# A change to a kernel

A Trainium2 kernel in Tile. Each change is traced through the code before it is run; then its result is given, and at the end why.

## The inputs

The reference program's inputs, by name, type and shape:

~~~text
x: float32 [16, 1024, 256]
adj: float32 [16, 1024, 1024]
L0_gnn_W_w: float32 [256, 256]
L0_gnn_W_b: float32 [256]
L0_gnn_a_w: float32 [512]
L0_gnn_a_b: float32 [1]
L1_gnn_weight: float32 [256, 256]
L1_gnn_bias: float32 [256]
L2_gnn_W_ioux: float32 [512, 256]
L2_gnn_b_ioux: float32 [512]
L2_gnn_W_iouh: float32 [512, 256]
L2_gnn_b_iouh: float32 [512]
L2_gnn_W_coux: float32 [256, 256]
L2_gnn_b_coux: float32 [256]
L2_gnn_W_couh: float32 [256, 256]
L2_gnn_b_couh: float32 [256]
L3_gnn_epsilon: float32 []
L3_gnn_W1: float32 [256, 1024]
L3_gnn_b1: float32 [1024]
L3_gnn_rms_weight: float32 [1024]
L3_gnn_W2: float32 [1024, 256]
L3_gnn_b2: float32 [256]
~~~

## The kernel

This version passes the check below. Parts that the changes do not touch are left out, as marked.

~~~python
from collections import deque
from contextlib import ExitStack
import concourse.bass as bass
import concourse.tile as tile
from concourse import mybir
from concourse.masks import make_identity
from concourse._compat import with_exitstack
F32 = mybir.dt.float32
AF = mybir.ActivationFunctionType
ALU = mybir.AluOpType
AX = mybir.AxisListType
PSUM = bass.MemoryType.PSUM
DRAM = bass.MemoryType.DRAM
P = 128
B, N, D, H = 16, 1024, 256, 1024
NT = N // P
DC = D // P
HC = H // P
S = 16
NS = P // S
# ... lines 21 to 27 stand in the diff
def bcast_row(ap, n):
    return bass.AP(tensor=ap.tensor, offset=ap.offset, ap=[[0, P], [1, n]])
@with_exitstack
def gnn_stack(ctx: ExitStack, tc: tile.TileContext, a: dict, out: bass.AP):
    nc = tc.nc
    const = ctx.enter_context(tc.tile_pool(name="const", bufs=1))
    dram = ctx.enter_context(tc.tile_pool(name="dram", bufs=1, space=DRAM))
    ident = const.tile([P, P], F32, name="ident")
    make_identity(nc, ident)
    ones = const.tile([P, P], F32, name="ones")
    nc.vector.memset(ones, 1.0)
    mhalf = const.tile([P, 1], F32, name="mhalf")
    nc.vector.memset(mhalf, -0.5)
    x2_d = dram.tile([B, N, D], F32, name="x2_d")
# ... lines 42 to 48 stand in the diff
        t = pool.tile(shape, F32, name=name + "_v")
        if mul == 1.0:
            nc.vector.tensor_scalar(t, src, eps, None, op0=ALU.add)
# ... lines 52 to 56 left out
    def ln_relu(small, big, x):
        mv = small.tile([P, NT, 2], F32, name="mv")
# ... lines 59 to 62 left out
        rs = inv_sqrt(small, mv[:, :, 1], LN_EPS, [P, NT], "rs")
        h = big.tile([P, NT, D], F32, name="h", bufs=2)
        for t in range(NT):
            nc.vector.tensor_scalar(h[:, t], x[:, t], mv[:, t, 0:1], rs[:, t : t + 1],
                                    op0=ALU.subtract, op1=ALU.mult)
            nc.scalar.activation(h[:, t], h[:, t], AF.Relu)
# ... lines 69 to 103 stand in the diff
            wp = st.enter_context(tc.tile_pool(name="w01", bufs=1))
            big = st.enter_context(tc.tile_pool(name="big01", bufs=1))
            small = st.enter_context(tc.tile_pool(name="small01", bufs=2))
            psum = st.enter_context(tc.tile_pool(name="psum01", bufs=2, space=PSUM))
            w0 = wp.tile([P, DC, D], F32, name="w0")
            nc.sync.dma_start(w0, a["W_wT"].rearrange("(c p) e -> p c e", p=P))
            w1 = wp.tile([P, DC, D], F32, name="w1")
            nc.sync.dma_start(w1, a["weight"].rearrange("(c p) e -> p c e", p=P))
            vec = {}
# ... lines 113 to 119 stand in the diff
                nc.sync.dma_start(we[:, :, D], a["W_b"].rearrange("(c p) -> p c", p=P))
                nc.sync.dma_start(a2, a["a_w"][D:].rearrange("(c p) -> p c", p=P))
            pv = psum.tile([P, D + 1], F32, name="pmm")
# ... lines 123 to 133 left out
                mv = small.tile([P, NT, 2], F32, name="mv")
# ... lines 135 to 140 left out
            def normed(x, scale, mv, name, bufs):
                shift = small.tile([P, NT], F32, name="shift")
                nc.vector.scalar_tensor_tensor(shift, mv[:, :, 0], -1.0, scale, op0=ALU.mult, op1=ALU.mult)
                h = big.tile([P, NT, D], F32, name=name, bufs=bufs)
                for t in range(NT):
                    nc.scalar.activation(h[:, t], x[:, t], AF.Relu, bias=shift[:, t : t + 1], scale=scale[:, t : t + 1])
                return h
            def sums(at, h, ag):
# ... lines 149 to 155 stand in the diff
                    else:
                        nc.vector.tensor_copy(ag[:, c, n0 : n0 + 512], pa)
                return [lambda n0=n0, c=c: part(n0, c) for n0 in (0, 512) for c in range(DC)]
            at, x, q, g, h1, h2, dis = {}, {}, {}, {}, {}, {}, {}
# ... lines 160 to 168 stand in the diff
                q[b] = big.tile([P, NT, D], F32, name="q")
# ... lines 170 to 176 stand in the diff
                g[b] = gs[b % 2]
                nc.scalar.activation(g[b][:, :, 0], f, AF.Exp, bias=v[:, D : D + 1])
                yield
                rg = small.tile([P, NT], F32, name="rg")
# ... lines 181 to 183 left out
                yield
            def layer_0(b, between):
                ds = big.tile([P, N], F32, name="ds")
                for n0 in (0, 512):
# ... lines 188 to 194 stand in the diff
                for part in sums(at[b], q[b], ag):
                    part()
                    if between:
                        between.pop(0)()
# ... lines 199 to 211 left out
                dis[b] = inv_sqrt(small, deg, DEG_EPS, [P, NT], "dis")
                zero = small.tile([P, NT], F32, name="zero")
                nc.vector.tensor_scalar(zero, deg, 0.0, None, op0=ALU.is_equal)
                safe = small.tile([P, NT], F32, name="safe")
# ... lines 216 to 229 stand in the diff
                h1[b] = normed(x[b], rd, mv, "h1", 2)
                for t in range(NT):
                    nc.gpsimd.tensor_tensor(x[b][:, t], x[b][:, t], vec["bias"], ALU.add)
            def layer_1(b, between):
# ... lines 234 to 238 left out
                for nt in range(NT):
                    po = psum.tile([P, D], F32, name="pmm")
                    for c in range(DC):
                        nc.tensor.matmul(po, ag[:, c, nt * P : (nt + 1) * P], w1[:, c], start=c == 0, stop=c == DC - 1)
                    nc.vector.scalar_tensor_tensor(x[b][:, nt], po, dis[b][:, nt : nt + 1], x[b][:, nt],
# ... lines 244 to 301 stand in the diff
                    part()
    def layer_2():
        with ExitStack() as st:
            wp = st.enter_context(tc.tile_pool(name="w2", bufs=1))
            psum = st.enter_context(tc.tile_pool(name="psum2", bufs=1, space=PSUM))
# ... lines 307 to 324 left out
            own = wp.tile([P, GB], F32, name="own")
            nc.vector.tensor_reduce(own, ident.rearrange("p (b j) -> p b j", b=GB), AX.X, ALU.add)
            before = wp.tile([P, GB, S], F32, name="before")
            nc.gpsimd.affine_select(out=before.rearrange("p b i -> p (b i)"), in_=ones, compare_op=ALU.is_gt, fill=0.0,
                                    base=0, pattern=[[1, P]], channel_multiplier=-1)
# ... lines 330 to 350 stand in the diff
                            if b == 0:
# ... lines 352 to 390 stand in the diff
                        ao, hr = loaded[b0]
                        if b % 2 == 0 and b + 2 < B:
                            load(b + 2)
                        pl = psum.tile([P, DC, n], F32, name="pf", bufs=3)
# ... lines 395 to 450 stand in the diff
                    self.hs = big.tile([P, DC, G2 * GR], F32, name="hs")
                    for c in range(DC):
                        nc.gpsimd.tensor_copy(self.hs[:, c].rearrange("p (b i) -> p b i", b=B),
                                              he[:, c, :, s * S : (s + 1) * S])
                    self.gr = big.tile([P, DC, G2 * GR], F32, name="gr")
                    self.gz = big.tile([P, G2, 2 * D], F32, name="gz")
                    self.tasks = [lambda k=k: self.z(k) for k in range(G2)] + [lambda k=k: self.r(k) for k in range(DC)]
                def r(self, e):
                    pg = psum.tile([P, 2 * D], F32, name="pf", bufs=3)
# ... lines 460 to 465 left out
                    pg = psum.tile([P, 2 * D], F32, name="pf", bufs=3)
# ... lines 467 to 484 left out
                def task(g, c, b4):
                    def run():
                        pf = psum.tile([P, 4, far], F32, name="pf", bufs=3)
                        nc.tensor.matmul(pf, h[:, g, c * P : (c + 1) * P], bd[:, g, b4 : b4 + 4, S : S + far],
                                         start=True, stop=True)
                        to = bxt[:, c, g * GB + b4 : g * GB + b4 + 4, P - far :]
                        return lambda: nc.vector.tensor_add(to, to, pf)
                    return 0.0067 * far, run
# ... lines 493 to 508 left out
            def change(dh, x, ai, fill):
                px = psum.tile([P, DC, G2 * GR], F32, name="pa")
                for g in range(G2):
                    for c in range(DC):
                        nc.tensor.matmul(px[:, c, g * GR : (g + 1) * GR], dh[:, g, c * P : (c + 1) * P], ai[:, g],
                                         start=g == 0 and c == 0, stop=True, skip_group_check=True)
                fill()
                dx = work.tile([P, DC, G2 * GR], F32, name="dx", bufs=1)
                nc.vector.tensor_copy(dx[:, 0], px[:, 0])
                nc.scalar.activation(dx[:, 1], px[:, 1], AF.Copy)
                for c in range(DC):
                    nc.vector.tensor_add(x[:, c], x[:, c], px[:, c])
                return dx
# ... lines 522 to 525 left out
                xr = psum.tile([P, G2, D], F32, name="pa")
# ... lines 527 to 560 left out
            def one_more(x, rx, h, ho, ai, tasks=()):
                tasks = list(tasks)
                def fill():
                    if tasks:
                        late.append(tasks.pop(0)())
                fill()
                dh = work.tile([P, G2, D], F32, name="dh", bufs=1)
# ... lines 568 to 573 left out
                while tasks:
                    fill()
                evict()
# ... lines 577 to 584 stand in the diff
                load_w(wh, "W_iouhT", "W_couhT")
                for task in gx.tasks:
                    task()()
# ... lines 588 to 593 left out
                behind = []
                for t in range(NT):
# ... lines 596 to 609 stand in the diff
                            todo = [(1.72, task) for task in gx_next.tasks[:2]] + [(0.86, task) for task in gx_next.tasks[2:]]
# ... lines 611 to 617 stand in the diff
                                i = max(range(2), key=lambda i: len(lists[i]) / max(sizes[i], 1))
                                todo.append(lists[i].pop(0))
                        total = sum(cost for cost, _ in todo)
                        spent = part = 0.0
                        def fill(weight):
                            nonlocal spent, part
                            part += weight
                            while todo and (part > 0.999 or spent + 0.5 * todo[0][0] < part * total):
# ... lines 626 to 633 stand in the diff
                                nc.vector.tensor_add(to, bxt[:, c, :, s * S : (s + 1) * S],
                                                     near[:, c].rearrange("p (b i) -> p b i", b=B))
                            else:
# ... lines 637 to 665 stand in the diff
                                with tc.For_i(0, n_more[1][s], 1):
                                    one_more(x, rx, h, ho, sub.ai)
                        if in_arms:
                            with more_or_not.Else():
                                for task in in_arms:
                                    late.append(task())
                                    if len(late) > 1:
                                        late.pop(0)()
# ... lines 674 to 682 stand in the diff
                            for c in range(DC):
                                for g in range(G2):
                                    nc.tensor.matmul(near[:, c, g * GR : (g + 1) * GR], h[:, g, c * P : (c + 1) * P],
                                                     sub.bd[:, g, :, :S], start=True, stop=True)
                            behind = far_tasks(bxt, h, sub)
# ... lines 688 to 695 stand in the diff
            wp = st.enter_context(tc.tile_pool(name="w3", bufs=1))
            big = st.enter_context(tc.tile_pool(name="big3", bufs=2))
            small = st.enter_context(tc.tile_pool(name="small3", bufs=2))
            psum = st.enter_context(tc.tile_pool(name="psum3", bufs=2, space=PSUM))
# ... lines 700 to 714 left out
            NH = 512
            at, x, hn, h = {}, {}, {}, {}
            def load(b):
# ... lines 718 to 724 stand in the diff
            def prepare(b):
                for t in range(NT):
                    nc.gpsimd.tensor_tensor(at[b][:, t, t * P : (t + 1) * P], at[b][:, t, t * P : (t + 1) * P], eye, ALU.add)
# ... lines 728 to 733 left out
                def part(n0, c):
                    pa = psum.tile([P, NH], F32, name="pa")
                    for mt in range(NT):
                        nc.tensor.matmul(pa, h[b][:, mt, c * P : (c + 1) * P], at[b][:, mt, n0 : n0 + NH],
                                         start=mt == 0, stop=mt == NT - 1)
                    if c == 0:
                        nc.scalar.copy(ag[:, c, n0 : n0 + NH], pa)
                    else:
                        nc.vector.tensor_copy(ag[:, c, n0 : n0 + NH], pa)
# ... lines 743 to 818 left out
def kernel(**inputs):
    import numpy as np
    import concourse.bacc as bacc
# ... lines 822 to 834 stand in the diff
        "a_w": i["L0_gnn_a_w"],
        "weight": i["L1_gnn_weight"],
# ... lines 837 to 863 left out
~~~

## The check

Each version is built for the chip and then run in the instruction-level simulator with its race detector on. The run must end, and the outputs must be finite and agree with the reference within bounds. A version can fail by a data race, a semaphore race, a deadlock, NaN or inf, wrong values, a read of memory that it has not written, or a refusal by the build. The simulator fills memory that was never written with NaN and refuses most reads of bytes that still belong to an earlier tile. Tile gives a tile its slot at its first write; tiles of one tag take their slots in the order in which the code first writes them, while other ready work may be reordered; a deadlock over slots is found when the kernel is built.

## Change 1, to the kernel above

~~~diff
--- before.py
+++ after.py
@@ -21,7 +21,7 @@
 G2 = 2
 GB = B // G2
 GR = GB * S
-K = 3
+KS = (1, 1, 2, 2, 2, 2, 2, 5)
 LN_EPS = 1e-5
 RMS_EPS = 1e-6
 DEG_EPS = 1e-5
@@ -42,7 +42,14 @@
     he_d = dram.tile([B, N, D], F32, name="he_d")
     heT_d = dram.tile([B, P, DC, N], F32, name="heT_d")
     hn_d = dram.tile([B, N, D], F32, name="hn_d")
-    dinv_d = dram.tile([B, N], F32, name="dinv_d")
+    hs_d = [[dram.tile([GB * P, D], F32, name=f"hs{t}_{g}_d") for g in range(G2)] for t in range(NT)]
+    near_d = dram.tile([NT * B * P, P + S], F32, name="near_d")
+    next_d = dram.tile([B, NT - 1, P, P - S], F32, name="next_d")
+    order_d = dram.tile([P, 2, P], mybir.dt.int32, name="order_d")
+    step = const.tile([P, P], F32, name="step")
+    nc.gpsimd.iota(step, pattern=[[1, P]], base=0, channel_multiplier=0, allow_small_or_imprecise_dtypes=True)
+    place = const.tile([P, NT * B], F32, name="place")
+    dinv = const.tile([P, B, NT], F32, name="dinv")
     def rows(ap):
         return ap.rearrange("(t p) d -> p t d", p=P)
     def inv_sqrt(pool, src, eps, shape, name, mul=1.0):
@@ -69,35 +76,88 @@
         return h
     base_d = dram.tile([B, P, DC, P], F32, name="base_d")
     more = [const.tile([1, N // S], mybir.dt.int32, name=f"more{k}") for k in range(2)]
-    def levels(pool, psum):
-        top = pool.tile([P, 2], F32, name="top")
-        for half in range(2):
-            n = GB // 2
-            nz = pool.tile([P, n, S, S], F32, name="nz")
-            nc.sync.dma_start(nz, a["adj_own"].rearrange("q (g b) j i -> (q g) b j i", g=G2)[:, half * n : (half + 1) * n])
+    def orders(pool, psum):
+        def piece(j0):
+            nz = pool.tile([P, S, P], F32, name="ad")
+            for t in range(NT):
+                nc.sync.dma_start(nz[t * B : (t + 1) * B], a["adj"][:, t * P + j0 : t * P + j0 + S, t * P : (t + 1) * P])
+            nc.vector.tensor_scalar(nz[:, :, j0:], nz[:, :, j0:], 0.0, 2.0, op0=ALU.not_equal, op1=ALU.mult)
+            return nz
+        def tile_(name, n=P):
+            return pool.tile([P, n], F32, name="o_" + name)
+        chain = tile_("chain")
+        nc.vector.memset(chain, 1.0)
+        for j0 in range(0, P, S):
+            nz = piece(j0)
+            for j in range(j0, min(j0 + S, P - 1)):
+                nc.vector.scalar_tensor_tensor(chain[:, j + 1 :], nz[:, j - j0, j + 1 :], chain[:, j : j + 1],
+                                               chain[:, j + 1 :], op0=ALU.mult, op1=ALU.max)
             yield
-            nc.vector.tensor_scalar(nz, nz, 0.0, None, op0=ALU.not_equal)
-            lev = pool.tile([P, n, S], F32, name="lev")
-            nc.vector.memset(lev, 1.0)
-            new = pool.tile([P, n, S], F32, name="new")
-            for j in range(S - 1):
-                m = S - 1 - j
-                nc.vector.scalar_tensor_tensor(new[:, :, :m], lev[:, :, j : j + 1].to_broadcast([P, n, m]), 1.0,
-                                               nz[:, :, j, j + 1 :], op0=ALU.add, op1=ALU.mult)
-                nc.vector.tensor_tensor(lev[:, :, j + 1 :], lev[:, :, j + 1 :], new[:, :, :m], ALU.max)
-                if j % 5 == 4:
-                    yield
-            nc.vector.tensor_reduce(top[:, half : half + 1], lev.rearrange("p b i -> p (b i)"), AX.X, ALU.max)
-        nc.vector.tensor_reduce(top[:, :1], top, AX.X, ALU.max)
+        key = tile_("key")
+        nc.vector.tensor_scalar(key, step, 1 / 256, 1.0, op0=ALU.mult, op1=ALU.add)
+        nc.vector.tensor_mul(key, key, chain)
+        junk = tile_("junk")
+        pos = tile_("pos")
+        for i in range(P):
+            nc.vector.scalar_tensor_tensor(junk, key, key[:, i : i + 1], ones, op0=ALU.is_lt, op1=ALU.mult,
+                                           accum_out=pos[:, i : i + 1])
+            if i % 32 == 31:
+                yield
         pt = psum.tile([P, 512], F32, name="pt")
-        nc.tensor.transpose(pt[:1, :P], top[:, :1], ident)
-        both = pool.tile([1, P], F32, name="both")
-        nc.vector.tensor_copy(both, pt[:1, :P])
-        most = pool.tile([1, N // S], F32, name="most")
-        nc.vector.tensor_reduce(most, both.rearrange("o (q g) -> o q g", g=G2), AX.X, ALU.max)
+        nc.tensor.transpose(pt[:, :P], pos, ident)
+        nc.vector.tensor_copy(place, pt[:, :P])
+        yield
+        node = tile_("key")
+        for p in range(P):
+            nc.vector.scalar_tensor_tensor(junk, pos, float(p), step, op0=ALU.is_equal, op1=ALU.mult,
+                                           accum_out=node[:, p : p + 1])
+            if p % 32 == 31:
+                yield
+        first = tile_("first", 2)
+        nc.gpsimd.iota(first[:, :1], pattern=[[0, 1]], base=0, channel_multiplier=P, allow_small_or_imprecise_dtypes=True)
+        of8 = tile_("of8", GB)
+        nc.vector.tensor_reduce(of8, ident.rearrange("p (q r) -> p r q", r=GB), AX.X, ALU.add)
+        nc.vector.scalar_tensor_tensor(junk[:, :GB], step[:, :GB], float(P), of8, op0=ALU.mult, op1=ALU.mult,
+                                       accum_out=first[:, 1:])
         for k in range(2):
-            nc.vector.tensor_scalar(most, most, float(K if k == 0 else 1), 0.0, op0=ALU.subtract, op1=ALU.max)
-            nc.vector.tensor_copy(more[k], most)
+            table = pool.tile([P, P], mybir.dt.int32, name="o_table")
+            nc.vector.tensor_scalar(junk, node, first[:, k : k + 1], None, op0=ALU.add)
+            nc.vector.tensor_copy(table, junk)
+            nc.gpsimd.dma_start(order_d[:, k], table)
+        yield
+        sub = tile_("sub")
+        nc.vector.memset(sub, 0.0)
+        for s in range(1, NS):
+            nc.vector.scalar_tensor_tensor(sub, pos, float(s * S), sub, op0=ALU.is_ge, op1=ALU.add)
+        nc.vector.memset(chain, 1.0)
+        for j0 in range(0, P, S):
+            nz = piece(j0)
+            for j in range(j0, min(j0 + S, P - 1)):
+                row = nz[:, j - j0, j + 1 :]
+                nc.vector.scalar_tensor_tensor(row, sub[:, j + 1 :], sub[:, j : j + 1], row, op0=ALU.is_equal, op1=ALU.mult)
+                nc.vector.scalar_tensor_tensor(chain[:, j + 1 :], row, chain[:, j : j + 1], chain[:, j + 1 :],
+                                               op0=ALU.mult, op1=ALU.max)
+            yield
+        top = tile_("top", NS)
+        for s in range(NS):
+            nc.vector.scalar_tensor_tensor(junk, sub, float(s), chain, op0=ALU.is_equal, op1=ALU.mult)
+            nc.vector.tensor_reduce(top[:, s : s + 1], junk, AX.X, ALU.max)
+        most = pool.tile([1, NS, NT], F32, name="o_most")
+        for s0 in range(0, NS, 4):
+            pt = psum.tile([P, 512], F32, name="pt")
+            for s in range(4):
+                nc.tensor.transpose(pt[:1, s * P : (s + 1) * P], top[:, s0 + s : s0 + s + 1], ident)
+            nc.vector.tensor_reduce(most[:, s0 : s0 + 4].rearrange("o s t -> o (s t)"),
+                                    pt[:1].rearrange("o (q b) -> o q b", b=B), AX.X, ALU.max)
+        need = pool.tile([1, NS, NT], F32, name="o_need")
+        nc.vector.memset(need, 1.0)
+        for k in range(1, S):
+            nc.vector.scalar_tensor_tensor(need, most, 2.0 ** k, need, op0=ALU.is_ge, op1=ALU.add)
+        for k in range(2):
+            left = pool.tile([1, NT, NS], F32, name="o_left")
+            for s in range(NS):
+                nc.vector.tensor_scalar(left[:, :, s], need[:, s], float(KS[s] + k), 0.0, op0=ALU.subtract, op1=ALU.max)
+            nc.vector.tensor_copy(more[k], left.rearrange("o t s -> o (t s)"))
         yield
     def layers_0_1():
         with ExitStack() as st:
@@ -113,7 +173,7 @@
             for name, n in (("W_b", D), ("bias", D)):
                 vec[name] = wp.tile([P, n], F32, name=name + "_sb")
                 nc.sync.dma_start(vec[name], bcast_row(a[name], n))
-            we = wp.tile([P, DC, D + 1], F32, name="we")
+            we = big.tile([P, DC, D + 1], F32, name="ad")
             nc.sync.dma_start(we[:, :, :D], a["W_w"].rearrange("(c p) d -> p c d", p=P))
             a2 = wp.tile([P, DC], F32, name="a2")
             with nc.allow_non_contiguous_dma(reason="two vectors, once"):
@@ -149,7 +209,7 @@
                 def part(n0, c):
                     pa = psum.tile([P, 512], F32, name="pa")
                     for mt in range(NT):
-                        nc.tensor.matmul(pa, h[:, mt, c * P : (c + 1) * P], at[:, mt, n0 : n0 + 512],
+                        nc.tensor.matmul(pa, h[:, mt, c * P : (c + 1) * P], at[n0 // 512][:, mt],
                                          start=mt == 0, stop=mt == NT - 1)
                     if c == 0:
                         nc.scalar.copy(ag[:, c, n0 : n0 + 512], pa)
@@ -160,9 +220,14 @@
             def load(b):
                 x[b] = big.tile([P, NT, D], F32, name="x", bufs=3)
                 nc.sync.dma_start(x[b], rows(a["x"][b]))
-                at[b] = big.tile([P, NT, N], F32, name="at", bufs=3)
-                for t in range(0, NT, 2):
-                    nc.sync.dma_start(at[b][:, t : t + 2], rows(a["adjT"][b])[:, t : t + 2])
+                at[b] = []
+                load_half(b)
+            def load_half(b):
+                n0 = 512 * len(at[b])
+                half = big.tile([P, NT, 512], F32, name="at", bufs=5)
+                for t in range(0, NT, 4):
+                    nc.sync.dma_start(half[:, t : t + 4], rows(a["adjT"][b])[:, t : t + 4, n0 : n0 + 512])
+                at[b].append(half)
             def prepare(b):
                 mv, rs = stats(x[b])
                 yield
@@ -170,7 +235,7 @@
                 f = small.tile([P, NT], F32, name="f")
                 for t in range(NT):
                     nc.vector.tensor_scalar(q[b][:, t], x[b][:, t], mv[:, t, 0:1], 0.0, op0=ALU.subtract, op1=ALU.max)
-                    junk = small.tile([P, D], F32, name="junk")
+                    junk = small.tile([P, D], F32, name="junk", bufs=1)
                     nc.vector.scalar_tensor_tensor(junk, q[b][:, t], rs[:, t : t + 1], v[:, :D],
                                                    op0=ALU.mult, op1=ALU.mult, accum_out=f[:, t : t + 1])
                     nc.gpsimd.tensor_tensor(x[b][:, t], x[b][:, t], vec["W_b"], ALU.add)
@@ -188,7 +253,7 @@
                     pd = psum.tile([P, 512], F32, name="pd")
                     for mt in range(NT):
                         k = mt % 4
-                        nc.tensor.matmul(pd[32 * k : 32 * (k + 1)], g[b][:, mt], at[b][:, mt, n0 : n0 + 512],
+                        nc.tensor.matmul(pd[32 * k : 32 * (k + 1)], g[b][:, mt], at[b][n0 // 512][:, mt],
                                          start=mt < 4, stop=mt >= 4)
                     nc.scalar.copy(ds[:, n0 : n0 + 512], pd)
                 ag = big.tile([P, DC, N], F32, name="ag", bufs=2)
@@ -216,14 +281,8 @@
                 nc.vector.tensor_add(safe, deg, zero)
                 nc.vector.reciprocal(safe, safe)
                 nc.vector.tensor_scalar(zero, zero, -1.0, 1.0, op0=ALU.mult, op1=ALU.add)
-                nc.vector.tensor_mul(safe, safe, zero)
-                return safe
-            def reshape(b, safe):
-                pdt = psum.tile([P, 512], F32, name="pt")
-                nc.tensor.transpose(pdt[:NT, :P], safe, ident)
-                dinv = small.tile([NT, P], F32, name="dinv")
-                nc.vector.tensor_copy(dinv, pdt[:NT, :P])
-                nc.gpsimd.dma_start(dinv_d[b].rearrange("(t p) -> t p", p=P), dinv)
+                nc.vector.tensor_mul(dinv[:, b], safe, zero)
+            def reshape(b):
                 mv, rs = stats(x[b])
                 rd = small.tile([P, NT], F32, name="rd")
                 nc.vector.tensor_mul(rd, rs, dis[b])
@@ -244,58 +303,111 @@
                                                    op0=ALU.mult, op1=ALU.add)
                 nc.gpsimd.dma_start(rows(x2_d[b]), x[b])
                 mv, rs = stats(x[b])
-                h2[b] = normed(x[b], rs, mv, "h2", 1)
+                h2[b] = normed(x[b], rs, mv, "h2", 2)
                 nc.gpsimd.dma_start(rows(he_d[b]), h2[b])
-            def turn(b):
+            def put_in_order(b):
+                ad = big.tile([P, NT, 2 * P], F32, name="ad")
+                nc.sync.dma_start(ad[:, 0, P:], a["adjT"][b, :P, :P])
+                nc.sync.dma_start(ad[:, 1:], bass.AP(tensor=a["adjT"].tensor, offset=a["adjT"].offset + b * N * N + P * N,
+                                                     ap=[[N, P], [P * N + P, NT - 1], [1, 2 * P]]))
+                ab = big.tile([P, NT, P], F32, name="ab")
+                nc.sync.dma_start(ab, rows(a["adj"][b])[:, :, :P])
+                if b not in h2:
+                    h2[b] = big.tile([P, NT, D], F32, name="h2", bufs=2)
+                    nc.sync.dma_start(h2[b], rows(he_d[b]))
+                to = big.tile([P, NT, P], F32, name="to")
+                nc.vector.tensor_tensor(to, step[:, None].to_broadcast([P, NT, P]),
+                                        place.rearrange("i (t b) -> i t b", b=B)[:, :, b : b + 1].to_broadcast([P, NT, P]),
+                                        ALU.is_equal)
+                nc.gpsimd.affine_select(out=ad[:, :, P:], in_=ad[:, :, P:], compare_op=ALU.is_gt, fill=0.0, base=0,
+                                        pattern=[[0, NT], [-1, P]], channel_multiplier=1)
+                nc.gpsimd.affine_select(out=ab[:, 0], in_=ab[:, 0], compare_op=ALU.is_ge, fill=0.0, base=0,
+                                        pattern=[[-1, P]], channel_multiplier=1)
+                nc.gpsimd.tensor_tensor(ad[:, :, P:], ad[:, :, P:], dinv[:, b][:, :, None].to_broadcast([P, NT, P]), ALU.mult)
+                nc.gpsimd.tensor_tensor(ad[:, 1:, :P], ad[:, 1:, :P],
+                                        dinv[:, b, 1:][:, :, None].to_broadcast([P, NT - 1, P]), ALU.mult)
+                yield
                 hT = big.tile([P, DC, N], F32, name="hT")
-                def part(c):
+                for c in range(DC):
                     for t0 in range(0, NT, 4):
                         pt = psum.tile([P, 512], F32, name="pt")
                         for t in range(4):
-                            nc.tensor.transpose(pt[:, t * P : (t + 1) * P], h2[b][:, t0 + t, c * P : (c + 1) * P], ident)
+                            nc.tensor.matmul(pt[:, t * P : (t + 1) * P], h2[b][:, t0 + t, c * P : (c + 1) * P], to[:, t0 + t],
+                                             start=True, stop=True)
                         if c == 0:
                             nc.scalar.copy(hT[:, c, t0 * P : (t0 + 4) * P], pt)
                         else:
                             nc.vector.tensor_copy(hT[:, c, t0 * P : (t0 + 4) * P], pt)
                     if c == DC - 1:
                         nc.gpsimd.dma_start(heT_d[b], hT)
-                def base():
-                    ab = big.tile([P, NT, P], F32, name="ab")
-                    nc.sync.dma_start(ab, rows(a["adj"][b])[:, :, :P])
-                    nc.gpsimd.affine_select(out=ab[:, 0], in_=ab[:, 0], compare_op=ALU.is_ge, fill=0.0, base=0,
-                                            pattern=[[-1, P]], channel_multiplier=1)
-                    dv = small.tile([P, P], F32, name="dv", bufs=1)
-                    nc.sync.dma_start(dv, bcast_row(dinv_d[b, :P], P))
-                    pb = psum.tile([P, DC, P], F32, name="pt")
-                    for c in range(DC):
-                        for j in range(NT):
-                            nc.tensor.matmul(pb[:, c], h2[b][:, j, c * P : (c + 1) * P], ab[:, j],
-                                             start=j == 0, stop=j == NT - 1)
-                    bo = small.tile([P, DC, P], F32, name="bo", bufs=1)
-                    nc.vector.tensor_mul(bo, pb, dv[:, None].to_broadcast([P, DC, P]))
-                    nc.gpsimd.dma_start(base_d[b], bo)
-                return [lambda: part(0), lambda: part(1), base]
-            nothing = lambda: None
-            rounds = levels(big, psum)
+                    yield
+                ao = big.tile([P, NT, 2 * P], F32, name="hT")
+                nc.gpsimd.memset(ao[:, NT - 1, P : P + S], 0.0)
+                for t0 in range(0, NT, 2):
+                    pt = psum.tile([P, 2, 2, P], F32, name="pt")
+                    for t in (t0, t0 + 1):
+                        nc.tensor.matmul(pt[:, t - t0, 0], ad[:, t, P:], to[:, t], start=True, stop=True)
+                        if t + 1 < NT:
+                            nc.tensor.matmul(pt[:, t - t0, 1], ad[:, t + 1, :P], to[:, t + 1], start=True, stop=True)
+                    n = 4 * P if t0 + 2 < NT else 3 * P
+                    got = ao[:, t0 : t0 + 2].rearrange("p t n -> p (t n)")[:, :n]
+                    pt = pt.rearrange("p t k n -> p (t k n)")[:, :n]
+                    if t0 % 4 == 0:
+                        nc.scalar.copy(got, pt)
+                    else:
+                        nc.vector.tensor_copy(got, pt)
+                        yield
+                nc.gpsimd.dma_start(near_d.rearrange("(t b j) n -> b j t n", t=NT, b=B)[b], ao[:, :, : P + S])
+                nc.gpsimd.dma_start(next_d[b].rearrange("t j n -> j t n"), ao[:, : NT - 1, P + S :])
+                pb = psum.tile([P, 512], F32, name="pt")
+                for j in range(NT):
+                    nc.tensor.matmul(pb[:, :D], ab[:, j], h2[b][:, j], start=j == 0, stop=j == NT - 1)
+                bs = small.tile([P, D], F32, name="bo", bufs=1)
+                nc.scalar.activation(bs, pb[:, :D], AF.Copy, scale=dinv[:, b, 0:1])
+                yield
+                pt = psum.tile([P, 512], F32, name="pt")
+                for c in range(DC):
+                    nc.tensor.matmul(pt[:, c * P : (c + 1) * P], bs[:, c * P : (c + 1) * P], to[:, 0], start=True, stop=True)
+                bo = small.tile([P, DC, P], F32, name="bo", bufs=1)
+                nc.vector.tensor_copy(bo, pt[:, :D].rearrange("p (c i) -> p c i", c=DC))
+                nc.gpsimd.dma_start(base_d[b], bo)
+                del h2[b]
+                yield
+            when = {4: (0, 1), 5: (2, 3)}
+            when.update({b + 2: (b,) for b in range(4, B)})
+            parts_of_orders = orders(big, psum)
             load(0)
+            load_half(0)
             for _ in prepare(0):
                 pass
             for i in range(B + 2):
                 if i + 1 < B:
                     load(i + 1)
-                turns = [nothing] + turn(i - 2) if i >= 2 else []
-                if i >= 2:
-                    next(rounds, None)
+                jobs = []
+                for b in when.get(i, ()):
+                    if b < i - 2:
+                        del h2[b]
+                    job = put_in_order(b)
+                    next(job)
+                    jobs += [lambda job=job: next(job)] * 6
+                per = -(-len(jobs) // 4)
+                slots = [jobs[k * per : (k + 1) * per] for k in range(4)]
+                def slot():
+                    for part in slots.pop(0):
+                        part()
+                    next(parts_of_orders, None)
                 if i < B:
-                    safe = layer_0(i, turns)
-                for part in turns:
-                    part()
+                    layer_0(i, [slot] * 4)
+                while slots:
+                    slot()
                 between = []
                 if i < B:
-                    between.append(lambda: reshape(i, safe))
+                    between.append(lambda: reshape(i))
                 if i + 1 < B:
                     rows_of = prepare(i + 1)
                     between += [lambda: next(rows_of)] * 3
+                    second = between[1]
+                    between[1] = lambda: (load_half(i + 1), second())
                 if 1 <= i <= B:
                     layer_1(i - 1, between)
                 for part in between:
@@ -330,21 +442,31 @@
             nc.vector.tensor_mul(before, before, own[:, :, None].to_broadcast([P, GB, S]))
             big = st.enter_context(tc.tile_pool(name="big2", bufs=2))
             work = st.enter_context(tc.tile_pool(name="work2", bufs=2))
-            def base_tasks(t, bxt, dv):
+            def base_tasks(t, bxt):
                 jts = [j for j in range(NT) if j != t - 1]
-                loaded = {}
+                loaded, state = {}, {}
                 def load(b):
                     ab = big.tile([P, NT, P], F32, name="ab")
                     nc.sync.dma_start(ab, rows(a["adj"][b])[:, :, t * P : (t + 1) * P])
                     hb = big.tile([P, NT, D], F32, name="hb")
+                    if t > 2:
+                        nc.sync.dma_start(hb[:, : t - 2], rows(hn_d[b])[:, : t - 2])
                     if t > 1:
-                        nc.sync.dma_start(hb[:, : t - 1], rows(hn_d[b])[:, : t - 1])
+                        nc.sync.dma_start(hb[:, t - 2], hs_d[t - 2][b // GB][b % GB * P : (b % GB + 1) * P])
                     nc.sync.dma_start(hb[:, t:], rows(he_d[b])[:, t:])
                     loaded[b] = ab, hb
                 def mask(b):
                     ab, _ = loaded[b]
                     nc.gpsimd.affine_select(out=ab[:, t], in_=ab[:, t], compare_op=ALU.is_ge, fill=0.0, base=0,
                                             pattern=[[-1, P]], channel_multiplier=1)
+                def summed(b, pb):
+                    if b not in state:
+                        to = big.tile([P, P], F32, name="to")
+                        nc.vector.tensor_scalar(to, step, place[:, t * B + b : t * B + b + 1], None, op0=ALU.is_equal)
+                        state[b] = [to]
+                        bs = big.tile([P, D], F32, name="bs")
+                        nc.scalar.activation(bs, pb, AF.Copy, scale=dinv[:, b, t : t + 1])
+                        state[b].append(bs)
                 def task(b, k, held):
                     def run():
                         if k == 0:
@@ -352,39 +474,46 @@
                                 mask(0)
                             if b + 1 < B:
                                 load(b + 1)
-                            held.append(psum.tile([P, DC, P], F32, name="pf", bufs=3))
+                            held.append(psum.tile([P, D], F32, name="pf", bufs=3))
                         pb = held[0]
                         ab, hb = loaded[b]
-                        todo = [(c, j) for c in range(DC) for j in jts][2 * k : 2 * k + 2]
-                        for c, j in todo:
-                            nc.tensor.matmul(pb[:, c], hb[:, j, c * P : (c + 1) * P], ab[:, j],
-                                             start=j == jts[0], stop=j == jts[-1])
+                        nc.tensor.matmul(pb, ab[:, jts[k]], hb[:, jts[k]], start=k == 0, stop=k == len(jts) - 1)
                         if k == len(jts) - 3 and b + 1 < B:
                             mask(b + 1)
                         if k == len(jts) - 1:
                             del loaded[b]
-                            return lambda: nc.vector.tensor_mul(
-                                bxt[:, :, b], pb, dv[:, b][:, None].to_broadcast([P, DC, P]))
+                            return lambda: summed(b, pb)
+                    return 0.43, run
+                def turn(b, held):
+                    def run():
+                        summed(b, held[0])
+                        to, bs = state.pop(b)
+                        pt = psum.tile([P, DC, P], F32, name="pf", bufs=3)
+                        for c in range(DC):
+                            nc.tensor.matmul(pt[:, c], bs[:, c * P : (c + 1) * P], to, start=True, stop=True)
+                        return lambda: nc.vector.tensor_copy(bxt[:, :, b], pt)
                     return 0.44, run
                 load(0)
-                tasks = deque()
+                tasks, turns = deque(), deque()
                 for b in range(B):
                     held = []
                     for k in range(len(jts)):
                         tasks.append(task(b, k, held))
+                        if k == 1 and turns:
+                            tasks.append(turns.popleft())
+                    turns.append(turn(b, held))
+                tasks.extend(turns)
                 return tasks
-            def last_tasks(t, bxt, dv):
+            def last_tasks(t, bxt):
                 n = P - S
                 loaded = {}
                 def load(b0):
                     ao = big.tile([P, 2, n], F32, name="ao")
-                    nc.sync.dma_start(ao, a["adj"][b0 : b0 + 2, (t - 1) * P : t * P, t * P + S : (t + 1) * P]
-                                      .rearrange("b p i -> p b i"))
+                    nc.sync.dma_start(ao, next_d[b0 : b0 + 2, t - 1].rearrange("b p i -> p b i"))
                     hr = big.tile([P, 2, D], F32, name="hr")
-                    nc.sync.dma_start(hr, hn_d[b0 : b0 + 2, (t - 1) * P : t * P].rearrange("b p d -> p b d"))
+                    nc.sync.dma_start(hr, hs_d[t - 1][b0 // GB][b0 % GB * P : (b0 % GB + 2) * P]
+                                      .rearrange("(b p) d -> p b d", p=P))
                     loaded[b0] = ao, hr
-                def scale(b0):
-                    nc.gpsimd.tensor_tensor(loaded[b0][0], loaded[b0][0], dv[:, b0 : b0 + 2, S:], ALU.mult)
                 def task(b):
                     def run():
                         b0 = b - b % 2
@@ -395,56 +524,48 @@
                         for c in range(DC):
                             nc.tensor.matmul(pl[:, c], hr[:, b - b0, c * P : (c + 1) * P], ao[:, b - b0],
                                              start=True, stop=True)
-                        if b % 2 and b + 1 < B:
-                            scale(b + 1)
                         to = bxt[:, :, b, S:]
                         return lambda: nc.vector.tensor_add(to, to, pl)
                     return 0.4, run
                 load(0)
-                return [task(b) for b in range(B)], lambda: scale(0)
+                return [task(b) for b in range(B)]
             def load_he(t):
                 he = big.tile([P, DC, B, P], F32, name="he")
                 for c in range(DC):
                     nc.sync.dma_start(he[:, c], heT_d[:, :, c, t * P : (t + 1) * P].rearrange("b p i -> p b i"))
                 return he
-            def load_dv(t):
-                dv = big.tile([P, B, P], F32, name="dv")
-                nc.sync.dma_start(dv, dinv_d[:, t * P : (t + 1) * P][None].to_broadcast([P, B, P]))
-                return dv
-            def load_dp(t):
-                n = min(P + S, N - t * P)
-                dp = big.tile([P, G2, P + S], F32, name="dp")
-                for g in range(G2):
-                    nc.sync.dma_start(dp[:, g, :n], dinv_d[g * GB : (g + 1) * GB, t * P : t * P + n][:, None]
-                                      .to_broadcast([GB, S, n]))
-                return dp
+            table = [wp.tile([P, G2, NT, NS], mybir.dt.int32, name=f"table{k}") for k in range(2)]
+            with nc.allow_non_contiguous_dma(reason="indices, once"):
+                for k in range(2):
+                    for g in range(G2):
+                        for t in range(NT):
+                            nc.sync.dma_start(table[k][:, g, t], bass.AP(
+                                tensor=order_d.tensor, offset=order_d.offset + ((t * B + g * GB) * 2 + k) * P,
+                                ap=[[2 * P, GB], [1, S], [S, NS]]))
+            def row(k, g, t, s):
+                return bass.IndirectOffsetOnAxis(ap=table[k][:, g, t, s : s + 1], axis=0)
             class Sub:
-                def __init__(self, t, s, dp):
-                    self.s, self.dp = s, dp
+                def __init__(self, t, s):
+                    self.s = s
                     self.n = P - s * S + (S if t + 1 < NT else 0)
-                    j0 = t * P + s * S
                     self.aj = big.tile([P, G2, P + S], F32, name="aj")
                     for g in range(G2):
-                        nc.sync.dma_start(self.aj[:, g, : self.n], bass.AP(
-                            tensor=a["adj"].tensor, offset=a["adj"].offset + g * GB * N * N + j0 * N + j0,
-                            ap=[[N * N, GB], [N, S], [1, self.n]]))
+                        nc.gpsimd.indirect_dma_start(out=self.aj[:, g], out_offset=None, in_=near_d[:, :],
+                                                     in_offset=row(0, g, t, s))
                 def own(self):
-                    aj, n = self.aj, self.n
-                    nc.gpsimd.tensor_tensor(aj[:, :, :n], aj[:, :, :n], self.dp[:, :, self.s * S : self.s * S + n],
-                                            ALU.mult)
-                    ai = big.tile([P, G2, GB * S], F32, name="ai")
+                    j0 = self.s * S
+                    self.ai = big.tile([P, G2, GB * S], F32, name="ai")
                     for g in range(G2):
-                        nc.gpsimd.tensor_tensor(ai[:, g].rearrange("p (b i) -> p b i", b=GB),
-                                                aj[:, g, :S][:, None].to_broadcast([P, GB, S]), before, ALU.mult)
-                    self.ai = ai
+                        nc.gpsimd.tensor_tensor(self.ai[:, g].rearrange("p (b i) -> p b i", b=GB),
+                                                self.aj[:, g, j0 : j0 + S][:, None].to_broadcast([P, GB, S]), before, ALU.mult)
                 def behind(self):
-                    n = self.n - S
+                    n, j0 = self.n - S, (self.s + 1) * S
                     self.bd = None
                     if n > 0:
                         self.bd = big.tile([P, G2, GB, P], F32, name="bd")
                         for g in range(G2):
                             nc.gpsimd.tensor_tensor(
-                                self.bd[:, g, :, :n], self.aj[:, g, S : S + n][:, None].to_broadcast([P, GB, n]),
+                                self.bd[:, g, :, :n], self.aj[:, g, j0 : j0 + n][:, None].to_broadcast([P, GB, n]),
                                 own[:, :, None].to_broadcast([P, GB, n]), ALU.mult)
             class Gates:
                 def __init__(self, he, s):
@@ -577,8 +698,7 @@
             with tc.manual_schedule(engines={mybir.EngineType.PE, mybir.EngineType.DVE, mybir.EngineType.Activation, mybir.EngineType.Pool}):
                 he = load_he(0)
                 gx = Gates(he, 0)
-                dp = load_dp(0)
-                sub = Sub(0, 0, dp)
+                sub = Sub(0, 0)
                 bxt = big.tile([P, DC, B, P], F32, name="bxt")
                 for c in range(DC):
                     nc.sync.dma_start(bxt[:, c], base_d[:, :, c].rearrange("b p i -> p b i"))
@@ -596,14 +716,14 @@
                     base_todo = deque()
                     if t + 1 < NT:
                         bxt_next = big.tile([P, DC, B, P], F32, name="bxt")
-                        dv_next = load_dv(t + 1)
-                        base_todo = base_tasks(t + 1, bxt_next, dv_next)
+                        base_todo = base_tasks(t + 1, bxt_next)
                     n_more = [nc.values_load_multi_w_load_instructions(
-                        more[k][0:1, t * NS : (t + 1) * NS], min_val=0, max_val=S - K - k,
+                        more[k][0:1, t * NS : (t + 1) * NS], min_val=0, max_val=S,
                         skip_runtime_bounds_check_because="a chain has at most S links")[1] for k in range(2)]
                     for s in range(NS):
                         ahead = (t, s + 1) if s + 1 < NS else (t + 1, 0)
-                        share = [base_todo.popleft() for _ in range(-(-len(base_todo) // (NS - s)))]
+                        K = KS[s]
+                        share = [base_todo.popleft() for _ in range(-(-len(base_todo) * (K + 1) // sum(k + 1 for k in KS[s:])))]
                         todo, gx_next = [], None
                         if s == 0:
                             gx_next = Gates(he, 1)
@@ -611,7 +731,11 @@
                             todo += share + behind
                         else:
                             if s == 1 and t + 1 < NT:
-                                he_next, dp_next = load_he(t + 1), load_dp(t + 1)
+                                he_next = load_he(t + 1)
+                            if s == 1 and t > 0:
+                                for g in range(G2):
+                                    nc.sync.dma_start(hn_d[g * GB : (g + 1) * GB, (t - 1) * P : t * P],
+                                                      hs_d[t - 1][g].rearrange("(b p) d -> b p d", p=P))
                             lists = [behind, share]
                             sizes = [len(x) for x in lists]
                             while any(lists):
@@ -626,8 +750,9 @@
                                 cost, task = todo.pop(0)
                                 spent += cost
                                 late.append(task() or (lambda: None))
+                        unit = 1 / (1.5 + 2.1 * K - 0.8)
                         x = work.tile([P, DC, G2 * GR], F32, name="x")
-                        fill(0.15)
+                        fill(unit)
                         for c in range(DC):
                             to = x[:, c].rearrange("p (b i) -> p b i", b=B)
                             if near is not None:
@@ -637,29 +762,28 @@
                                 nc.vector.tensor_copy(to, bxt[:, c, :, s * S : (s + 1) * S])
                         if (t, s) != (0, 0):
                             gx.seed_zc()
-                        sub_next = Sub(*ahead, dp if ahead[0] == t else dp_next) if ahead[0] < NT else None
+                        sub_next = Sub(*ahead) if ahead[0] < NT else None
                         sub.behind()
+                        h = work.tile([P, G2, D], F32, name="h")
                         ho = work.tile([P, G2, D], F32, name="ho")
-                        rx = round_(x, x, None, None, lambda: fill(0.2), ho)
-                        if s == 0 and t > 0:
-                            scale_last()
+                        if K == 1:
+                            nc.gpsimd.memset(ho, 0.0)
+                        rx = round_(x, x, None, None, lambda: fill(1.0 if K == 1 else 1.3 * unit), h if K == 1 else ho)
+                        gx = gx_next
+                        if s > 0 and sub_next:
+                            gx = Gates(he if ahead[0] == t else he_next, ahead[1])
+                        if sub_next:
+                            sub_next.own()
                         dh = ho
                         for k in range(1, K):
-                            dx = change(dh, x, sub.ai, lambda: fill(0.12))
-                            if k == 1:
-                                gx = gx_next
-                                if s > 0 and sub_next:
-                                    gx = Gates(he if ahead[0] == t else he_next, ahead[1])
-                            in_arms = gx.tasks if gx and s > 0 else ()
+                            dx = change(dh, x, sub.ai, lambda: fill(0.8 * unit))
                             if k < K - 1:
                                 dh = work.tile([P, G2, D], F32, name="dh", bufs=1)
-                                rx = round_(dx, x, rx, ho, lambda: fill(0.2), dh)
+                                rx = round_(dx, x, rx, ho, lambda: fill(1.3 * unit), dh)
                                 nc.gpsimd.tensor_tensor(ho, ho, dh, ALU.add)
-                                if sub_next:
-                                    sub_next.own()
                             else:
-                                h = work.tile([P, G2, D], F32, name="h")
                                 rx = round_(dx, x, rx, None, lambda: fill(1.0), h)
+                        in_arms = gx.tasks if gx and s > 0 else ()
                         with tc.If(n_more[0][s] > 0, preferred_fallthrough_block=False) as more_or_not:
                             one_more(x, rx, h, ho, sub.ai, in_arms)
                             with tc.If(n_more[1][s] > 0, preferred_fallthrough_block=False):
@@ -674,9 +798,9 @@
                                 evict()
                         if gx:
                             gx.seed_r()
-                        j0 = t * P + s * S
                         for g in range(G2):
-                            nc.gpsimd.dma_start(hn_d[g * GB : (g + 1) * GB, j0 : j0 + S], h[:, g])
+                            nc.gpsimd.indirect_dma_start(out=hs_d[t][g][:, :], out_offset=row(1, g, t, s), in_=h[:, g],
+                                                         in_offset=None)
                         near = None
                         if s + 1 < NS:
                             near = psum.tile([P, DC, G2 * GR], F32, name="pa")
@@ -688,8 +812,8 @@
                         elif t + 1 < NT:
                             next_block(h, sub.bd, 0, False)
                             near = pnx
-                            behind, scale_last = last_tasks(t + 1, bxt_next, dv_next)
-                            bxt, he, dp = bxt_next, he_next, dp_next
+                            behind = last_tasks(t + 1, bxt_next)
+                            bxt, he = bxt_next, he_next
                         sub = sub_next
     def layer_3():
         with ExitStack() as st:
@@ -718,7 +842,8 @@
                 x[b] = big.tile([P, NT, D], F32, name="x", bufs=3)
                 hn[b] = big.tile([P, NT, D], F32, name="hn", bufs=1)
                 nc.sync.dma_start(x[b], rows(x2_d[b]))
-                nc.sync.dma_start(hn[b], rows(hn_d[b]))
+                nc.sync.dma_start(hn[b][:, : NT - 1], rows(hn_d[b])[:, : NT - 1])
+                nc.sync.dma_start(hn[b][:, NT - 1], hs_d[NT - 1][b // GB][b % GB * P : (b % GB + 1) * P])
                 at[b] = big.tile([P, NT, N], F32, name="at")
                 for t in range(0, NT, 2):
                     nc.sync.dma_start(at[b][:, t : t + 2], rows(a["adjT"][b])[:, t : t + 2])
@@ -822,13 +947,10 @@
     from concourse.bass_utils import run_bass_kernel_spmd
     i = {k: np.asarray(v) for k, v in inputs.items()}
     adj = i["adj"]
-    nq = N // S
-    own = np.stack([adj[:, q * S : (q + 1) * S, q * S : (q + 1) * S] for q in range(nq)])
     given = {
         "x": i["x"],
         "adj": adj,
         "adjT": adj.transpose(0, 2, 1),
-        "adj_own": own,
         "W_w": i["L0_gnn_W_w"],
         "W_wT": i["L0_gnn_W_w"].T,
         "W_b": i["L0_gnn_W_b"],
~~~

### Trace

1. Diff in order.
   - Constants: `K = 3` becomes `KS`.
   - DRAM: `dinv_d` goes; `hs_d`, `near_d`, `next_d`, `order_d` come. Const: `step`, `place`, `dinv`.
   - `levels` becomes `orders` (tags `ad`, `o_*`, PSUM `pt`).
   - `we` moves to tag `ad`; `at` becomes halves with 5 buffers; `junk` gets one buffer; `h2` gets two.
   - `turn` becomes `put_in_order` (`ad`, `ab`, `to`, `hT` twice, `bo` twice, `pt`), with a new driver loop.
   - Layer 2: `base_tasks` gains a `turn`; `last_tasks` reads `next_d` and `hs_d`; `Sub` gathers; `h` is scattered; the rounds follow `KS[s]`.
   - Layer 3 reads `hs_d[7]` for the last block. The input `adj_own` goes.

2. Does `orders` give a valid permutation? `nz` is 0 or 2, so `chain[i] = max(chain[i], 2*chain[j])`, at most 2^127. The key is `chain*(1 + i/256)`, below 1.5*2^127, hence finite. Keys are distinct, and each edge raises the key. `pos[:, i]` counts the smaller keys. `junk` has a full output, and `accum_out` takes one column. `place` is the transpose, [i, t*16+b]. `node[:, p]` sums `(pos == p)*step`, the node at position p. `key` and `node` share `o_key`, but key's last read is in the pos loop. It closes.

3. Are the tables right? Partition is t*16+b. For k=0 the base is partition*128, which is the `near_d` row (t b j). For k=1, `of8[p, r]` is 1 where p%8 == r, so the base is (b%8)*128, the row in `hs_d[t][g]`. The read of `order_d` at `((t*B+g*GB)*2+k)*P` with `[2P,8],[1,16],[16,8]` puts position s*16+i on partition (b,i), column s. The values are integers below 2^24, exact in fp32.

4. Are the counts of further rounds right? The second chain multiplies rows by equality of `sub`, so `top` holds 2^(L-1). `need` adds one for each k in 1..15 with most >= 2^k, giving L. `left` is L-KS[s] and L-KS[s]-1, clamped at 0. `pt[:1]` columns are s*128+t*16+b, so the reduction yields (s t), and `left` is written as (t s), as `more` is read. It closes.

5. SBUF in layers 0/1, change per partition in bytes: at -16384 (5*16384 against 3*32768), h2 +8192, to +4096, ad +8192, nz -4096, lev and new -512, top, both and most -800, o_* about +3936, we -2080, const +1536, junk -1024, small dinv -1024, dv -512. The sum is about -480. The old version fitted, so this fits. PSUM keeps `pmm`, `pa`, `pd`, `pt` with two buffers, 8 banks; `[P,2,2,P]` is exactly 2 KiB.

6. Generator counts. `orders` yields 8+4+1+4+1+8+1 = 27 times, four per trip. `place` is written in next 13 (i=3), before the first `put_in_order` at i=4. `put_in_order` yields 1+2+2+1+1 = 7: one at creation and six jobs, no StopIteration. At i=4 there are 12 jobs, `per` 3; at i=6 there are 6, `per` 2; at i=17 b=15 runs in `while slots`.

7. Can tag `ad` (one buffer) deadlock? At i=4, ad(0) then ad(1) are written first, while job 0 runs wholly before job 1 and needs nothing of job 1. The piece of next 19 comes after slot 2's job parts and waits for ad(1); job 1's remaining parts need no piece. At i=6, pieces 25 and 26 wait for ad(4), released by the ao loop in slot 1, whose `pt` tiles precede the `pt` of next 27 in slot 2. No cycle. These layers have no manual schedule in the printed lines, so ready work may pass.

8. `h2` with two buffers: at i=4, reloaded 0 and 1, then h2(3) takes the slot of 0; at i=5, reloaded 2 takes the slot of 1 and h2(4) waits only for job 2. The `he_d` rows reloaded were written at i=1..3. `at`: two halves each of i-1 and i, plus the first of i+1, make five; the second half of i+1 waits for a half of i-1, whose readers do not need it. `bo`: the second tile's writer reads `pt`, after the matmuls reading `bs`. `hT`: `ao` waits for the store to `heT_d`.

9. Contents of `put_in_order`. `ad[:, t, P:]` is adjT block (t,t), and `ad[:, t, :P]` is (t,t-1): offset P*N, step P*N+P, six further steps end at row 7P, column 6P, in bounds. `ad[:, 0, :P]` is never written and never read. Masks: source < target in `ad`, source >= target in `ab`. At t0=6 only 3*P columns are read of `pt`, all written. `ao[:, 7, P:P+S]` is memset to 0 and the unwritten remainder is not stored, as `next_d` takes `: NT - 1`.

10. Layer 2 gathers. `aj` gets all 144 columns. `own` reads j0..j0+16. `behind` reads from (s+1)*16 over n: at s=7, t<7, columns 128..143, written; at t=7 n=0. The order is topological, so `before` (column position > row position) drops no edge.

11. Base tasks. `pb` is [target, d]: the scale `dinv[:, b, t]` belongs to the target partition. `turn` gives [d, position]. Bank count of `pf` at `turn` for b < 15, without a pending tile: pb(b), the open pb(b+1), `pt`: three of three. Does `summed` run twice? For b=15 `turn` follows its last task directly, so the late lambda may find `b not in state` after the pop and write `to` and `bs` again from the same `pb`. The tile `pb` is still that tile, and the second outputs have no reader; wasteful, harmless. At s=7 the share is len*6/6, all of it.

12. Who writes the moved reads? `base_tasks(t+1)` in block t reads hn_d blocks up to t-2, copied at s=1 of block t-1 or earlier, and `hs_d[t-1]`, finished. `last_tasks(t+1)` reads `hs_d[t]` after its eighth scatter. Layer 3 reads hn_d 0..6 and `hs_d[7]`. Each position hits a distinct row, so the scatter covers all rows with no duplicates, which the Trainium skill's DMA page requires within one scatter. Pool gathers before `own`, and the previous `aj` reader comes earlier on Pool, so the manual order closes.

13. Rounds. K=1: `h` is the round's output and `ho` is 0, so `one_more` applies h-ho = h. K=2: first output `ho`, then `h`. K=5: `ho += dh` for k=1..3. `fill(1.0)` empties `todo` in every K. `gx` switches after the first round; the old code switched before the second, so later rounds did not depend on the old object. `round_`, `evict` and late's popping are left out.

14. Engine rules: Pool touches no PSUM in the new lines; DVE ops take at most one PSUM tensor; ScalarE reads PSUM with a [P,1] SBUF scale. The raw view `order_d.tensor` resembles the earlier `bcast_row(dinv_d[...])`; whether a whole tile gives these attributes is not printed.

15. Weighing: no fault follows from the steps. The riskiest new access is the row scatter into `hs_d` and its later plain reads, closed by the distinct positions of `pos` and by tracked DRAM tiles. The tight points are `ad` with one buffer and `pf` with three, both counted through. The forecast is a pass, with residual risk in left-out lines.

Verdict before the run: it passes the check (chance of passing: 79 in 100).

### Result

The version deadlocked.

~~~text
DeadlockException: Deadlock detected!
Tile ao_11215 (needed by I-11216, InstDMACopy from kernel.py::512) is waiting for a slot of tag 'ao' (without tag= or offset=, a tile's tag is its name) of pool 'big2' (bufs=2); all of that tag's slots are held by ao_11056, ao_11205.
Tile he_11442 (needed by I-11443, InstDMACopy from kernel.py::535) is waiting for a slot of tag 'he' (without tag= or offset=, a tile's tag is its name) of pool 'big2' (bufs=2); all of that tag's slots are held by he_8254, he_8584.
Tile ab_8866 (needed by I-8867, InstDMACopy from kernel.py::450) is waiting for a slot of tag 'ab' (without tag= or offset=, a tile's tag is its name) of pool 'big2' (bufs=2); all of that tag's slots are held by ab_8422, ab_8652.
Tile hb_8868 (needed by I-8869, InstDMACopy from kernel.py::456) is waiting for a slot of tag 'hb' (without tag= or offset=, a tile's tag is its name) of pool 'big2' (bufs=2); all of that tag's slots are held by hb_8424, hb_8654.
Tile pf_8701 (needed by I-8700, BassTileConditionalBlock from kernel.py::787) is waiting for a slot of tag 'pf' (without tag= or offset=, a tile's tag is its name) of pool 'psum2' (bufs=3); only 1 of that tag's slots is held (by pf_8656), but this control-flow block can't start until as many are free as its body uses.
If the tiles on a line above must be live at the same time, raise bufs= for their tag or give some of them another tag.
  line 982, in kernel: with tile.TileContext(nc) as tc:
~~~

## Trying a fix

The deciding line is the one for `pf_8701`: the `tc.If` at 787 cannot start because `pf_8656` holds one of three `pf` slots. From s=1 on, its arms run the four `gx.tasks`, so it likely needs all three. `base_tasks` makes 16*7+16 = 128 tasks. The new `share` takes ceil(128*2/25) = 11 at s=0, ending after k=2 of b=1. At s=1 it takes ceil(117*2/23) = 11, ending after k=5 of b=2. The accumulator of b=2, `pf_8656`, is then open, and its k=6 stands behind the block. The old 112/8 = 14 tasks were two whole accumulations. The `ab`, `hb`, `he` and `ao` lines follow from the stall. Shares can be cut between accumulations; more buffers would only hide the straddling.

~~~diff
--- before.py
+++ after.py
@@ -495,14 +495,15 @@
                     return 0.44, run
                 load(0)
-                tasks, turns = deque(), deque()
+                groups, turns = deque(), deque()
                 for b in range(B):
-                    held = []
+                    held, group = [], []
                     for k in range(len(jts)):
-                        tasks.append(task(b, k, held))
+                        group.append(task(b, k, held))
                         if k == 1 and turns:
-                            tasks.append(turns.popleft())
+                            group.append(turns.popleft())
                     turns.append(turn(b, held))
-                tasks.extend(turns)
-                return tasks
+                    groups.append(group)
+                groups[-1].extend(turns)
+                return groups
             def last_tasks(t, bxt):
                 n = P - S
@@ -724,5 +725,6 @@
                         ahead = (t, s + 1) if s + 1 < NS else (t + 1, 0)
                         K = KS[s]
-                        share = [base_todo.popleft() for _ in range(-(-len(base_todo) * (K + 1) // sum(k + 1 for k in KS[s:])))]
+                        share = [task for _ in range(len(base_todo) * (K + 1) // sum(k + 1 for k in KS[s:]))
+                                 for task in base_todo.popleft()]
                         todo, gx_next = [], None
                         if s == 0:
~~~

Sixteen whole groups are now dealt out as 1, 1, 2, 2, 2, 2, 2, 4, so every accumulator receives its last matmul before the block of its sub-block. Only `bs` and `to` in SBUF cross a block, and its arms do not use those tags in the printed lines. The risks are a last `summed` still pending in `late` at a block, which left-out lines of `round_` decide, 33 tasks at s=7, and a second fault in later blocks. Chance of passing: 70 in 100.

The patched version was refused by the build.

~~~text
ValueError: Unable to balance aps with more than 3 dims for APs table0_8214 and order_d_91 with shapes [128, 8, 1, 1] and [8, 16, 8, 1]; aps [[128, 128], [1, 8], [1, 1], [1, 1]] and [[256, 8], [1, 16], [16, 8], [1, 1]]
  Generated at kernel.py:543
  line 984, in kernel: with tile.TileContext(nc) as tc:
~~~

### A second try, on top of the first

The first fault is gone: no `pf` line remains, and the deadlock had hidden a refusal. Since the first run did not stop here, this test likely comes after slots are assigned. The load of `table[k][:, g, t]` from `order_d` reads `[[2 * P, GB], [1, S], [S, NS]]`. Its innermost step is 16, not 1, so a fourth dim `[1, 1]` is added: `[8, 16, 8, 1]` against the limit of three. The change introduced that layout, keeping positions s*16+i in order. A repair must make the eight indices of one (b, i) adjacent in DRAM. Permuting in the conversion copy to `table` does so and leaves 32 loads; splitting the load would need 256. The other printed new DMAs end in a unit step and have at most three dims.

~~~diff
--- before.py
+++ after.py
@@ -123,5 +123,5 @@
             table = pool.tile([P, P], mybir.dt.int32, name="o_table")
             nc.vector.tensor_scalar(junk, node, first[:, k : k + 1], None, op0=ALU.add)
-            nc.vector.tensor_copy(table, junk)
+            nc.vector.tensor_copy(table.rearrange("p (i s) -> p i s", s=NS), junk.rearrange("p (s i) -> p i s", i=S))
             nc.gpsimd.dma_start(order_d[:, k], table)
         yield
@@ -543,5 +543,5 @@
                             nc.sync.dma_start(table[k][:, g, t], bass.AP(
                                 tensor=order_d.tensor, offset=order_d.offset + ((t * B + g * GB) * 2 + k) * P,
-                                ap=[[2 * P, GB], [1, S], [S, NS]]))
+                                ap=[[2 * P, GB], [NS, S], [1, NS]]))
             def row(k, g, t, s):
                 return bass.IndirectOffsetOnAxis(ap=table[k][:, g, t, s : s + 1], axis=0)
~~~

Word i*8+s of an `order_d` row now holds position s*16+i, and the load steps 8 over i and 1 over s, so partition (b, i), column s receives the same value as intended. The source has three dims with unit inner step, the form of the old `aj` load. Values, sizes and tiles stay the same. The risk is what the refusal hid: the indirect DMAs, races and values have not yet been run. Chance of passing: 70 in 100.

The patched version passed the check.

The run confirms that the deadlock and the refusal are gone and the outputs agree; the patched version was not run on a chip. The patch cures both faults and gives up only the finer cut of shares: s=0 takes 7 tasks instead of 11.

"Only `bs` and `to` in SBUF cross a block" is false: prefetched `ab` and `hb` cross too. "A repair must" is too strong, as the try's own 256 loads show. "More buffers would only hide the straddling" is too strong as well: it was not tried, and whether PSUM has room for a fourth `pf` slot is not printed. Whether a `summed` is still pending in `late` at a block rests on left-out lines; the first try named this as a risk, and the passing run shows that it stopped no block.

## Why change 1 failed

The rule comes from the message: a control-flow block "can't start until as many are free as its body uses". A `pf` tile whose last matmul stands behind the block in the manual PE order therefore cannot be freed for it. Only one of the three slots was held and the block still could not start, so its body uses all three. Before the change, each share held whole accumulations, so none was open at a block.

The second rule comes from the refusal: a DMA whose innermost step is above 1 spends one more dim, and the two sides together must balance within three.

On a chip. The build stops while the instructions are being ordered, so no program exists and nothing reaches a chip.

The trace in hindsight. Step 11 counted `pf` at `turn` and evaluated the share only at s=7 ("len*6/6, all of it"). It never computed s=0 or s=1, and step 1 did not list the new `share` formula. Step 13 noted that `fill(1.0)` empties `todo`, but did not ask which `pb` was still open when the following `tc.If` began. It was assumed that slots suffice if each task is counted alone.

Step 15's claim that `pf` was "counted through" is therefore false. Step 12's "the manual order closes" covered only Pool and `aj`, not PE across the block.

Step 3 checked where the read of `order_d` puts each value, and that holds, but it did not count the dims of a load with an inner step of 16.

The possible double `summed` for the last batch in step 11 was called harmless. The patched version still puts that turn directly after the last task, so it did not decide the case.

To carry over. When a change alters how a list of matmul tasks is cut between steps that end in a `tc.If`, compute the cut for each step and check that the tiles of a tag still in use across a block leave as many slots free as its body uses. For a new DMA, count the dims as well as the addresses, with one more where the innermost step is above 1.
